# Whole fused block in one raw kernel: GroupNorm, spectral convolution, causal attention and top-2 expert FFN on five hand-synchronised engines

A Trainium2 kernel in raw Bass, reviewed for correctness before it was run.

## The reference

~~~python
import numpy as np
import jax
import jax.numpy as jnp
def _softmax(x, axis=-1):
    return jax.nn.softmax(x, axis=axis)
def _gelu(x):
    return jax.nn.gelu(x, approximate=True)
def _silu(x):
    return jax.nn.silu(x)
def _sigmoid(x):
    return jax.nn.sigmoid(x)
def _layernorm(x, axis=-1, eps=1e-05):
    m = jnp.mean(x, axis=axis, keepdims=True)
    v = jnp.var(x, axis=axis, keepdims=True)
    return (x - m) / jnp.sqrt(v + eps)
def _scatter_add(tgt, idx, src, axis=0):
    return tgt.at[idx].add(src)
def _segment_sum(src, seg, n):
    return jax.ops.segment_sum(src, seg, n)
kernel_name = 'mk_conv_attn_hybrid_d2_conv_nhwc1024_r4_ac42e3'
def setup_inputs(seed: int=0):
    np.random.seed(seed)
    _w = jnp.asarray
    def _rec_inputs():
        import jax
        import jax.numpy as jnp
        _gk = jax.random.key(seed)
        x = -7.109e-05 + 0.9999 * jax.random.normal(jax.random.fold_in(_gk, 1), (16, 16, 16, 256), jnp.float32)
        return x
    x = _rec_inputs()
    def _L0_conv_setup():
        import jax, jax.numpy as jnp
        import numpy as np
        import math
        B, T, IN_CH, OUT_CH, L = (16, 16, 16, 16, 256)
        MODES = 16
        HEADS = 4
        MIDCH = 32
        C_CONST = 1.0
        def timestep_embedding(t, dim):
            half = dim // 2
            freqs = jnp.exp(-math.log(10000.0) * jnp.arange(half, dtype=jnp.float32) / half)
            args = t[:, None] * freqs[None, :]
            return jnp.concatenate([jnp.sin(args), jnp.cos(args)], axis=-1)
        key = jax.random.key(seed)
        k1, k2, k3, k4 = jax.random.split(key, 4)
        scale_w = 1.0 / (IN_CH * OUT_CH)
        scale_e = 1.0 / (MIDCH * MODES)
        x = jax.random.normal(k1, (B, T, IN_CH, L), dtype=jnp.float32)
        t = jax.random.uniform(k2, (T,), dtype=jnp.float32) * 1000.0
        weights1 = scale_w * jax.random.uniform(k3, (IN_CH, OUT_CH, MODES, 2), dtype=jnp.float32)
        ke_weights = scale_e * jax.random.uniform(k4, (HEADS, MIDCH // HEADS, 2 * MODES), dtype=jnp.float32)
        ke_bias = jnp.zeros((1, 1, 2 * MODES), dtype=jnp.float32)
        return {'x': x, 't': t, 'weights1': weights1, 'ke_weights': ke_weights, 'ke_bias': ke_bias}
    _L0_conv_all = _L0_conv_setup()
    _L0_conv_in = {k: v for k, v in _L0_conv_all.items() if k in ('t', 'weights1', 'ke_weights', 'ke_bias')}
    del _L0_conv_all
    def _L1_attn_setup():
        import jax, jax.numpy as jnp
        import numpy as np
        D_MODEL = 256
        key = jax.random.key(seed)
        kx, kq, kk, kv, ko = jax.random.split(key, 5)
        s = 1.0 / np.sqrt(D_MODEL)
        return {'x': jax.random.normal(kx, (4, 1024, D_MODEL), dtype=jnp.float32), 'W_q': jax.random.normal(kq, (D_MODEL, D_MODEL), dtype=jnp.float32) * s, 'W_k': jax.random.normal(kk, (D_MODEL, D_MODEL), dtype=jnp.float32) * s, 'W_v': jax.random.normal(kv, (D_MODEL, D_MODEL), dtype=jnp.float32) * s, 'W_o': jax.random.normal(ko, (D_MODEL, D_MODEL), dtype=jnp.float32) * s}
    _L1_attn_all = _L1_attn_setup()
    _L1_attn_in = {k: v for k, v in _L1_attn_all.items() if k in ('W_q', 'W_k', 'W_v', 'W_o')}
    del _L1_attn_all
    def _L1_ffn_setup():
        import jax, jax.numpy as jnp
        import numpy as np
        B, S, D = (4, 512, 256)
        E, K = (8, 2)
        DFF = 4 * D
        key = jax.random.key(seed)
        k1, k2, k3, k4 = jax.random.split(key, 4)
        x = jax.random.normal(k1, (B, S, D), dtype=jnp.float32)
        router_w = jax.random.normal(k2, (D, E), dtype=jnp.float32) * (1.0 / np.sqrt(D))
        w_fc = jax.random.normal(k3, (E, D, DFF), dtype=jnp.float32) * (1.0 / np.sqrt(D))
        w_proj = jax.random.normal(k4, (E, DFF, D), dtype=jnp.float32) * (1.0 / np.sqrt(DFF))
        return {'x': x, 'router_w': router_w, 'w_fc': w_fc, 'w_proj': w_proj}
    _L1_ffn_all = _L1_ffn_setup()
    _L1_ffn_in = {k: v for k, v in _L1_ffn_all.items() if k in ('router_w', 'w_fc', 'w_proj')}
    del _L1_ffn_all
    return {'x': x, 'L0_conv_t': _L0_conv_in['t'], 'L0_conv_weights1': _L0_conv_in['weights1'], 'L0_conv_ke_weights': _L0_conv_in['ke_weights'], 'L0_conv_ke_bias': _L0_conv_in['ke_bias'], 'L1_attn_W_q': _L1_attn_in['W_q'], 'L1_attn_W_k': _L1_attn_in['W_k'], 'L1_attn_W_v': _L1_attn_in['W_v'], 'L1_attn_W_o': _L1_attn_in['W_o'], 'L1_ffn_router_w': _L1_ffn_in['router_w'], 'L1_ffn_w_fc': _L1_ffn_in['w_fc'], 'L1_ffn_w_proj': _L1_ffn_in['w_proj']}
def reference(x, L0_conv_t, L0_conv_weights1, L0_conv_ke_weights, L0_conv_ke_bias, L1_attn_W_q, L1_attn_W_k, L1_attn_W_v, L1_attn_W_o, L1_ffn_router_w, L1_ffn_w_fc, L1_ffn_w_proj):
    import jax
    import jax.numpy as jnp
    def _L0_conv_ref(x, t, weights1, ke_weights, ke_bias):
        import jax, jax.numpy as jnp
        import numpy as np
        import math
        B, T, IN_CH, OUT_CH, L = (16, 16, 16, 16, 256)
        MODES = 16
        HEADS = 4
        MIDCH = 32
        C_CONST = 1.0
        def timestep_embedding(t, dim):
            half = dim // 2
            freqs = jnp.exp(-math.log(10000.0) * jnp.arange(half, dtype=jnp.float32) / half)
            args = t[:, None] * freqs[None, :]
            return jnp.concatenate([jnp.sin(args), jnp.cos(args)], axis=-1)
        emb = timestep_embedding(t, MIDCH)
        thc = emb.reshape(T, HEADS, MIDCH // HEADS)
        thm = jnp.einsum('thc,hcm->thm', thc, ke_weights)
        thm = jnp.tile(thm, (1, IN_CH // HEADS, 1)) + ke_bias
        wt = thm.reshape(T, IN_CH, MODES, 2)
        w_temb = wt[..., 0] + 1j * wt[..., 1]
        w = weights1[..., 0] + 1j * weights1[..., 1]
        x_ft = jnp.fft.rfft(x, axis=-1)[..., :MODES]
        out = x_ft * w_temb[None]
        out = jnp.einsum('btix,iox->btox', out, w)
        norm = jnp.einsum('tix,iox->tox', jnp.abs(w_temb), jnp.abs(w)) + 1e-12
        norm = jax.nn.relu(norm / C_CONST - 1.0) + 1.0
        out = out / norm[None]
        nf = L // 2 + 1
        out_ft = jnp.zeros((B, T, OUT_CH, nf), dtype=out.dtype).at[..., :MODES].set(out)
        return jnp.fft.irfft(out_ft, n=L, axis=-1)
    def _L1_attn_ref(x, W_q, W_k, W_v, W_o):
        import jax, jax.numpy as jnp
        import numpy as np
        D_MODEL = 256
        B, T, D = x.shape
        q = jnp.einsum('btd,ed->bte', x, W_q)
        k = jnp.einsum('btd,ed->bte', x, W_k)
        v = jnp.einsum('btd,ed->bte', x, W_v)
        scale = 1.0 / jnp.sqrt(jnp.asarray(D, x.dtype))
        scores = jnp.einsum('bqd,bkd->bqk', q, k) * scale
        causal = jnp.tril(jnp.ones((T, T), dtype=bool))
        scores = jnp.where(causal, scores, -jnp.inf)
        att = jax.nn.softmax(scores, axis=-1)
        y = jnp.einsum('bqk,bkd->bqd', att, v)
        out = jnp.einsum('btd,ed->bte', y, W_o)
        return out
    def _L1_ffn_ref(x, router_w, w_fc, w_proj):
        import jax, jax.numpy as jnp
        import numpy as np
        B, S, D = (4, 512, 256)
        E, K = (8, 2)
        DFF = 4 * D
        b, s, d = x.shape
        flat_x = x.reshape(b * s, d)
        router_logits = flat_x @ router_w
        router_probs = jax.nn.softmax(router_logits, axis=-1)
        topk_w, topk_idx = jax.lax.top_k(router_probs, K)
        topk_w = topk_w / jnp.sum(topk_w, axis=-1, keepdims=True)
        combine = jnp.sum(jax.nn.one_hot(topk_idx, E, dtype=flat_x.dtype) * topk_w[..., None], axis=1)
        out = jnp.zeros_like(flat_x)
        for e in range(E):
            h = jax.nn.gelu(flat_x @ w_fc[e], approximate=False)
            out = out + combine[:, e:e + 1] * (h @ w_proj[e])
        return out.reshape(b, s, d)
    def _gn(v, G=32, eps=1e-05):
        B_, H_, W_, C_ = v.shape
        g = v.reshape(B_, H_, W_, G, C_ // G)
        m = jnp.mean(g, axis=(1, 2, 4), keepdims=True)
        s = jnp.var(g, axis=(1, 2, 4), keepdims=True)
        return ((g - m) / jnp.sqrt(s + eps)).reshape(v.shape)
    def _ln_c(v, eps=1e-06):
        m = jnp.mean(v, axis=-1, keepdims=True)
        s = jnp.var(v, axis=-1, keepdims=True)
        return (v - m) / jnp.sqrt(s + eps)
    def _ln_t(v, eps=1e-05):
        m = jnp.mean(v, axis=-1, keepdims=True)
        s = jnp.var(v, axis=-1, keepdims=True)
        return (v - m) / jnp.sqrt(s + eps)
    def _to_tokens(v):
        B_, H_, W_, C_ = v.shape
        return v.reshape(B_, H_ * W_, C_)
    def _from_tokens(t, like):
        return t.reshape(like.shape)
    x = x + _L0_conv_ref(_gn(x), L0_conv_t, L0_conv_weights1, L0_conv_ke_weights, L0_conv_ke_bias)
    t = _to_tokens(x)
    t = t + _L1_attn_ref(_ln_t(t), L1_attn_W_q, L1_attn_W_k, L1_attn_W_v, L1_attn_W_o)
    t = t + _L1_ffn_ref(_ln_t(t), L1_ffn_router_w, L1_ffn_w_fc, L1_ffn_w_proj)
    x = _from_tokens(t, x)
    return x
_drawn_inputs = setup_inputs
def setup_inputs(seed=0):
    import zlib
    import numpy as np
    out = dict(_drawn_inputs(seed))
    spreads = {'L0_conv_ke_bias': (0.0, 0.8)}
    factors = {'L0_conv_t': 43.902, 'L0_conv_weights1': 8.0, 'L0_conv_ke_weights': 200.0}
    for name, (base, spread) in spreads.items():
        noise = np.random.default_rng([zlib.crc32(name.encode()), seed]).standard_normal(out[name].shape)
        drawn = base * np.exp(spread * noise) if base else spread * noise
        out[name] = jnp.asarray(drawn.astype(out[name].dtype))
    for name, factor in factors.items():
        out[name] = (out[name] * factor).astype(out[name].dtype)
    return out
~~~

## The kernel

A first version; none has passed the check yet.

The kernel computes the whole hybrid block in one launch with x resident in SBUF. The Fourier steps become matmuls, W_q/W_k and W_v/W_o are folded into two 256x256 products, and the FFN runs densely over all eight experts with a top-2 weight per token. Attention is software-pipelined over the sixteen batches, and square roots go to GpSimd as `pow` so that ScalarE changes tables rarely. Dependencies between engines are explicit counting semaphores, whose thresholds inside the loops are computed from the loop index.

~~~python
from contextlib import ExitStack
import numpy as np
import concourse.bass as bass
from concourse import mybir
F32 = mybir.dt.float32
ALU = mybir.AluOpType
ACT = mybir.ActivationFunctionType
AX_X = mybir.AxisListType.X
P = 128
B, HT, WI, D = 16, 16, 16, 256
TOK = B * HT * WI
SEQ = HT * WI
NT = TOK // P
DH = D // P
MODES = 16
MC = 2 * MODES
NG = WI * MC // P
HEADS, MIDCH = 4, 32
GN_EPS, LN_EPS = 1e-5, 1e-5
E, DFF = 8, 1024
FC = DFF // P
TT = 512
NTT = TOK // TT
MASKED = -1e30
MAGIC = 1.5 * 2.0 ** 23
TWO_PI = 2.0 * np.pi
PI_LOW = 3.1415925
def two_pi_parts():
    parts, rest = [], TWO_PI
    for _ in range(3):
        step = 2.0 ** (np.floor(np.log2(rest)) - 8)
        parts.append(float(np.floor(rest / step) * step))
        rest -= parts[-1]
    return parts + [float(np.float32(rest))]
def constants():
    l = np.arange(D)
    x = np.arange(MODES)
    angle = 2 * np.pi * np.outer(l, x) / D
    dft = np.stack([np.cos(angle), -np.sin(angle)], axis=-1).reshape(D, MC)
    weight = np.where(x == 0, 1.0, 2.0)[:, None] / D
    idft = np.stack([np.cos(angle.T) * weight, -np.sin(angle.T) * weight], axis=1).reshape(MC, D)
    same_mode = np.repeat(np.repeat(np.eye(MODES), 2, 0), 2, 1)
    c, c2 = np.arange(MC)[:, None] % 2, np.arange(MC)[None, :] % 2
    sign_r = np.where((c == 1) & (c2 == 0), -1.0, 1.0)
    sign_i = np.where((c == 0) & (c2 == 1), 1.0, -1.0)
    masks = np.stack([same_mode * sign_r, same_mode * sign_i, same_mode * (c == 0)], axis=1)
    masks = np.tile(masks, (4, 1, 1))
    q, k = np.arange(P)[:, None], np.arange(P)[None, :]
    causal = np.concatenate([np.zeros((P, P)), np.where(k <= q, 0.0, MASKED)], axis=1)
    half = MIDCH // 2
    steps = -np.float32(np.log(10000.0)) * np.arange(half, dtype=np.float32) / np.float32(half)
    freqs = np.exp(steps.astype(np.float64)).astype(np.float32)
    angles = np.stack([np.tile(freqs, 2), np.repeat([1.0, 0.0], half), np.repeat([0.0, 1.0], half)], axis=1)
    f = np.float32
    return {
        "c_dft": dft.astype(f), "c_idft": idft.astype(f), "c_masks": masks.astype(f),
        "c_causal": causal.astype(f), "c_ident": np.eye(P, dtype=f),
        "c_group": np.kron(np.eye(P // 8), np.full((8, 8), 1 / 8)).astype(f),
        "c_angles": angles.astype(f),
    }
def hybrid_block(nc, x_tok_d, x_ch_d, t_d, mixr_w_d, mixi_w_d, temb_rw_d, temb_iw_d, bias_d, wq_d, wk_d, wv_d, wo_t_d,
                 router_d, w_fc_d, w_proj_d, c_dft_d, c_idft_d, c_masks_d, c_causal_d, c_ident_d, c_group_d,
                 c_angles_d, out_d):
    with ExitStack() as ctx:
        def sb(name, shape, dt=F32):
            return ctx.enter_context(nc.sbuf_tensor(name, shape, dt))
        def ps(name):
            return ctx.enter_context(nc.psum_tensor(name, [P, 512], F32))
        def sem(name):
            return ctx.enter_context(nc.semaphore(name))
        x = sb("x", [P, NT, D])
        xc = sb("xc", [P, DH, TOK])
        ident = sb("ident", [P, P])
        causal = sb("causal", [P, SEQ])
        dft = sb("dft", [P, DH, MC])
        idft = sb("idft", [MC, D])
        masks = sb("masks", [P, 3, MC])
        group = sb("group", [P, P])
        angles = sb("angles", [MIDCH, 3])
        wq, wk, wv, wo_t = (sb(n, [P, DH, D]) for n in ("wq", "wk", "wv", "wo_t"))
        router = sb("router", [P, DH, E])
        mixr_w = sb("mixr_w", [P, NG, WI, 2])
        mixi_w = sb("mixi_w", [P, NG, WI, 2])
        mix_r = sb("mix_r", [P, NG, WI, MODES, 2])
        mix_i = sb("mix_i", [P, NG, WI, MODES, 2])
        mix_abs = sb("mix_abs", [P, NG, WI, MODES, 2])
        sq = sb("sq", [P, NG * WI, 2])
        wabs = sb("wabs", [P, NG * WI])
        temb_rw = sb("temb_rw", [MIDCH, P])
        temb_iw = sb("temb_iw", [MIDCH, P])
        bias = sb("bias", [P, 2])
        t_row = sb("t_row", [MIDCH, HT])
        ang = sb("ang", [MIDCH, 4, HT])
        emb = sb("emb", [MIDCH, HT])
        temb = sb("temb", [P, 2, HT])
        tsq = sb("tsq", [P, 2, HT])
        tabs = sb("tabs", [P, HT])
        inv = sb("inv", [P, NG * HT])
        gst = sb("gst", [P, 8, 6])
        gmv = sb("gmv", [P, 8, 2])
        ggm = sb("ggm", [P, 8, 2])
        gtmp = sb("gtmp", [P, 3, 8])
        zr = sb("zr", [P, NG, B, HT])
        zi = sb("zi", [P, NG, B, HT])
        spec = sb("spec", [MC, TOK])
        qk_w = sb("qk_w", [P, DH, D])
        vo_w = sb("vo_w", [P, DH, D])
        spec_b = sb("spec_b", [MC, SEQ])
        st1, st2 = sb("st1", [P, 2, 6]), sb("st2", [P, 2, 6])
        mv1, mv2 = sb("mv1", [P, 2, 2]), sb("mv2", [P, 2, 2])
        rs1, rs2 = sb("rs1", [P, 2]), sb("rs2", [P, 2])
        xn = sb("xn", [P, 2, D])
        xn2 = sb("xn2", [P, 2, D])
        xn_t = sb("xn_t", [P, DH, SEQ])
        xn2_t = sb("xn2_t", [P, DH, SEQ])
        g_t = sb("g_t", [P, DH, SEQ])
        v_b = sb("v_b", [P, 2, D])
        s_b = sb("s_b", [P, 3 * P])
        p_b = sb("p_b", [P, 3 * P])
        p_t = sb("p_t", [P, 3 * P])
        nmax = sb("nmax", [P, 2])
        rsum = sb("rsum", [P, 2])
        rinv = sb("rinv", [P, 2])
        logits = sb("logits", [P, NT, E])
        hot = sb("hot", [P, 4, NT, E])
        top = sb("top", [P, 4, NT])
        combine = sb("combine", [P, NT, E])
        fc = sb("fc", [P, DH, DFF])
        proj = sb("proj", [P, FC, D])
        h = sb("h", [P, FC, TT])
        psT1, psT2, psG, psV, psS, psP, psO, psI = banks = [ps(n) for n in (
            "psT1", "psT2", "psG", "psV", "psS", "psP", "psO", "psI")]
        ld_emb, ld_xc, ld_x, ld_qkvo, ld_gn, ld_conv, ld_attn = (
            sem(n) for n in ("ld_emb", "ld_xc", "ld_x", "ld_qkvo", "ld_gn", "ld_conv", "ld_attn"))
        emb_step, emb_ready, sin_ready, temb_mm, temb_step, temb_ready = (
            sem(n) for n in ("emb_step", "emb_ready", "sin_ready", "temb_mm", "temb_step", "temb_ready"))
        mix_built, wabs_step, wabs_ready, norm_mm, inv_step, inv_ready = (
            sem(n) for n in ("mix_built", "wabs_step", "wabs_ready", "norm_mm", "inv_step", "inv_ready"))
        qkvo_mm, qkvo_ready = sem("qkvo_mm"), sem("qkvo_ready")
        gn_step, gn_stats, gn_mm, gn_done = (sem(n) for n in ("gn_step", "gn_stats", "gn_mm", "gn_done"))
        dft_mm, z_ready, mix_mm, spec_ready = (sem(n) for n in ("dft_mm", "z_ready", "mix_mm", "spec_ready"))
        spec_copied, idft_mm, x1_ready, ln1_step, xn_ready = (
            sem(n) for n in ("spec_copied", "idft_mm", "x1_ready", "ln1_step", "xn_ready"))
        t1_mm, xnt_ready, g_mm, gt_ready, v_mm, v_ready, s_mm = (
            sem(n) for n in ("t1_mm", "xnt_ready", "g_mm", "gt_ready", "v_mm", "v_ready", "s_mm"))
        s_masked, nmax_ready, probs_ready, pt_mm, pt_ready, pv_mm, rinv_ready = (
            sem(n) for n in ("s_masked", "nmax_ready", "probs_ready", "pt_mm", "pt_ready", "pv_mm", "rinv_ready"))
        x2_ready, ln2_step, xn2_ready, t2_mm, xn2t_ready, r_mm, logits_ready, xn2t_kept = (
            sem(n) for n in ("x2_ready", "ln2_step", "xn2_ready", "t2_mm", "xn2t_ready", "r_mm", "logits_ready", "xn2t_kept"))
        csel_ready, top_exp = sem("csel_ready"), sem("top_exp")
        power, power_ready = sb("power", [P, 2, NG * WI]), sem("power_ready")
        gn_rs, rs1_ready, rs2_ready = sem("gn_rs"), sem("rs1_ready"), sem("rs2_ready")
        csel = sb("csel", [P, 4])
        rank = sb("rank", [P, NT, E])
        top_step, ld_w, up_mm, h_ready, down_mm, added, out_done = (
            sem(n) for n in ("top_step", "ld_w", "up_mm", "h_ready", "down_mm", "added", "out_done"))
        block = ctx.enter_context(nc.Block())
        @block.sync
        def _(sp):
            sp.dma_start(t_row[:, :], t_d.rearrange("(a t) -> a t", a=1).broadcast_to([MIDCH, HT])).then_inc(ld_emb, 16)
            sp.dma_start(angles[:, :], c_angles_d).then_inc(ld_emb, 16)
            sp.dma_start(temb_rw[:, :], temb_rw_d).then_inc(ld_emb, 16)
            sp.dma_start(temb_iw[:, :], temb_iw_d).then_inc(ld_emb, 16)
            sp.dma_start(bias[:, :], bias_d).then_inc(ld_emb, 16)
            sp.dma_start(group[:, :], c_group_d).then_inc(ld_gn, 16)
            for c in range(4):
                n = TOK // 4
                sp.dma_start(xc[:, :, c * n:(c + 1) * n],
                             x_ch_d.rearrange("(h p) n -> p h n", p=P)[:, :, c * n:(c + 1) * n]).then_inc(ld_xc, 16)
            sp.dma_start(x[:, :, :], x_tok_d.rearrange("(n p) d -> p n d", p=P)).then_inc(ld_x, 16)
            with sp.Fori(0, E) as e:
                sp.wait_ge(down_mm, e * (4 * NTT))
                sp.dma_start(fc[:, :, :], w_fc_d[bass.ds(e, 1)].rearrange("a (h p) f -> p (a h) f", p=P)).then_inc(ld_w, 16)
                sp.dma_start(proj[:, :, :], w_proj_d[bass.ds(e, 1)].rearrange("a (c p) d -> p (a c) d", p=P)).then_inc(ld_w, 16)
            sp.wait_ge(added, E * NTT * 4)
            sp.dma_start(out_d.rearrange("(n p) d -> p n d", p=P), x[:, :, :]).then_inc(out_done, 16)
            sp.wait_ge(out_done, 16)
        @block.gpsimd
        def _(pool):
            nc.gpsimd.memset(power[:, 0, :], 0.5).then_inc(power_ready, 1)
            nc.gpsimd.memset(power[:, 1, :], -0.5).then_inc(power_ready, 1)
            pool.wait_ge(power_ready, 2)
            pool.wait_ge(ld_conv, 16 * 4)
            for src, dst, m in ((mixr_w, mix_r, 0), (mixi_w, mix_i, 1)):
                for g in range(NG):
                    nc.gpsimd.tensor_tensor(
                        dst[:, g], src[:, g].unsqueeze(2).broadcast_to([P, WI, MODES, 2]),
                        masks[:, m].rearrange("p (a x c) -> p a x c", a=1, c=2).broadcast_to([P, WI, MODES, 2]),
                        ALU.mult).then_inc(mix_built, 1)
            pool.wait_ge(wabs_step, 2)
            nc.gpsimd.tensor_tensor(wabs[:, :], wabs[:, :], power[:, 0, :], ALU.pow).then_inc(wabs_ready, 1)
            pool.wait_ge(wabs_ready, 1)
            for g in range(NG):
                nc.gpsimd.tensor_tensor(
                    mix_abs[:, g], wabs[:, g * WI:(g + 1) * WI].rearrange("p (o x c) -> p o x c", x=1, c=1).broadcast_to([P, WI, MODES, 2]),
                    masks[:, 2].rearrange("p (a x c) -> p a x c", a=1, c=2).broadcast_to([P, WI, MODES, 2]),
                    ALU.mult).then_inc(mix_built, 1)
            pool.wait_ge(temb_step, 4)
            nc.gpsimd.tensor_tensor(tabs[:, :], tabs[:, :], power[:, 0, 0:HT], ALU.pow).then_inc(temb_ready, 1)
            with pool.Fori(0, 4) as c:
                pool.wait_ge(gn_step, c * 7 + 7)
                nc.gpsimd.tensor_tensor(gtmp[:, 2, :], gtmp[:, 2, :], power[:, 1, 0:8], ALU.pow).then_inc(gn_rs, 1)
            def rsqrt(b, rs, step, ready):
                pool.wait_ge(step, b * 5 + 5)
                nc.gpsimd.tensor_tensor(rs[:, :], rs[:, :], power[:, 1, 0:2], ALU.pow).then_inc(ready, 1)
            def copy_spec(b):
                pool.wait_ge(idft_mm, b)
                nc.gpsimd.tensor_copy(spec_b[:, :], spec[:, bass.ds(b * SEQ, SEQ)]).then_inc(spec_copied, 1)
            ln1, ln2 = (rs1, ln1_step, rs1_ready), (rs2, ln2_step, rs2_ready)
            pool.wait_ge(spec_ready, WI)
            nc.gpsimd.tensor_copy(spec_b[:, :], spec[:, 0:SEQ]).then_inc(spec_copied, 1)
            copy_spec(1)
            rsqrt(0, *ln1)
            copy_spec(2)
            rsqrt(1, *ln1)
            with pool.Fori(2, B - 1) as k:
                copy_spec(k + 1)
                rsqrt(k, *ln1)
                rsqrt(k - 2, *ln2)
            rsqrt(B - 1, *ln1)
            rsqrt(B - 3, *ln2)
            rsqrt(B - 2, *ln2)
            rsqrt(B - 1, *ln2)
        @block.scalar
        def _(act):
            act.dma_start(mixr_w[:, :, :, :], mixr_w_d).then_inc(ld_conv, 16)
            act.dma_start(mixi_w[:, :, :, :], mixi_w_d).then_inc(ld_conv, 16)
            act.dma_start(masks[:, :, :], c_masks_d).then_inc(ld_conv, 16)
            act.dma_start(dft[:, :, :], c_dft_d.rearrange("(h p) m -> p h m", p=P)).then_inc(ld_conv, 16)
            for dst, src in ((wq, wq_d), (wk, wk_d), (wv, wv_d), (wo_t, wo_t_d)):
                act.dma_start(dst[:, :, :], src.rearrange("(h p) d -> p h d", p=P)).then_inc(ld_qkvo, 16)
            act.dma_start(ident[:, :], c_ident_d).then_inc(ld_attn, 16)
            act.dma_start(idft[:, :], c_idft_d).then_inc(ld_attn, 16)
            act.dma_start(causal[:, :], c_causal_d).then_inc(ld_attn, 16)
            act.dma_start(router[:, :, :], router_d.rearrange("(h p) e -> p h e", p=P)).then_inc(ld_attn, 16)
            act.wait_ge(emb_ready, 1)
            nc.scalar.activation(emb[:, :], ang[:, 0, :], ACT.Sin).then_inc(sin_ready, 1)
            for w, bank in ((qk_w, psG), (vo_w, psV)):
                act.wait_ge(qkvo_mm, 1 if w is qk_w else 2)
                nc.scalar.activation(w[:, :, :], bank[:, :], ACT.Copy).then_inc(qkvo_ready, 1)
            def front(b):
                act.wait_ge(t1_mm, b + 1)
                if not isinstance(b, int) or b > 0:
                    act.wait_ge(s_mm, b * 2)
                nc.scalar.activation(xn_t[:, :, :], psT1[:, :], ACT.Copy).then_inc(xnt_ready, 1)
                act.wait_ge(g_mm, b + 1)
                nc.scalar.activation(g_t[:, :, :], psG[:, :], ACT.Copy, scale=float(D) ** -0.5).then_inc(gt_ready, 1)
            def values(b):
                act.wait_ge(v_mm, b + 1)
                if not isinstance(b, int) or b > 0:
                    act.wait_ge(pv_mm, b)
                nc.scalar.activation(v_b[:, :, :], psV[:, :], ACT.Copy).then_inc(v_ready, 1)
            def softmax(b):
                act.wait_ge(nmax_ready, b + 1)
                if not isinstance(b, int) or b > 0:
                    act.wait_ge(pt_mm, b)
                    act.wait_ge(rinv_ready, b)
                nc.scalar.activation(p_b[:, 0:P], s_b[:, 0:P], ACT.Exp, bias=nmax[:, 0:1],
                                     accum_out=rsum[:, 0:1]).then_inc(probs_ready, 1)
                nc.scalar.activation(p_b[:, P:3 * P], s_b[:, P:3 * P], ACT.Exp, bias=nmax[:, 1:2],
                                     accum_out=rsum[:, 1:2]).then_inc(probs_ready, 1)
            front(0)
            values(0)
            softmax(0)
            with act.Fori(1, B) as b:
                front(b)
                values(b)
                softmax(b)
            act.wait_ge(top_step, 12)
            nc.scalar.activation(top[:, 3, :], top[:, 2, :], ACT.Exp).then_inc(top_exp, 1)
            with act.Fori(0, E * NTT) as n:
                for f in range(FC):
                    act.wait_ge(up_mm, n * FC + f + 1)
                    if f == 0:
                        act.wait_ge(down_mm, n * 4)
                    nc.scalar.activation(h[:, f, :], banks[f % 4][:, :], ACT.Gelu).then_inc(h_ready, 1)
        @block.vector
        def _(dve):
            steps = [0]
            def link(ins):
                steps[0] += 1
                ins.then_inc(emb_step, 1)
                dve.wait_ge(emb_step, steps[0])
            v = nc.vector
            def alone(s, value):
                dve.wait_ge(ld_emb, 16 * 5)
                dve.wait_ge(s, value)
            dve.wait_ge(ld_emb, 16 * 5)
            a, turns, near = ang[:, 0, :], ang[:, 1, :], ang[:, 2, :]
            link(v.tensor_scalar(a, t_row[:, :], angles[:, 0:1], None, ALU.mult))
            link(v.tensor_scalar(turns, a, 1 / TWO_PI, MAGIC, ALU.mult, ALU.add))
            link(v.tensor_scalar(turns, turns, MAGIC, None, ALU.subtract))
            for part in two_pi_parts():
                link(v.scalar_tensor_tensor(a, turns, -part, a, ALU.mult, ALU.add))
            link(v.tensor_scalar(a, a, PI_LOW, -PI_LOW, ALU.min, ALU.max))
            link(v.scalar_tensor_tensor(near, a, -1.0, a, ALU.mult, ALU.min))
            link(v.tensor_scalar(near, near, np.pi / 2, angles[:, 2:3], ALU.add, ALU.mult))
            v.scalar_tensor_tensor(a, a, angles[:, 1:2], near, ALU.mult, ALU.add).then_inc(emb_ready, 1)
            dve.wait_ge(ld_conv, 16 * 4)
            flat = mixr_w[:, :, :, :].rearrange("p g o c -> p (g o) c")
            v.tensor_tensor(sq[:, :, :], flat, flat, ALU.mult).then_inc(wabs_step, 1)
            dve.wait_ge(wabs_step, 1)
            v.tensor_tensor(wabs[:, :], sq[:, :, 0], sq[:, :, 1], ALU.add).then_inc(wabs_step, 1)
            dve.wait_ge(temb_mm, 1)
            for c in range(2):
                v.tensor_scalar(temb[:, c, :], psT1[:, c * HT:(c + 1) * HT], bias[:, c:c + 1], None,
                                ALU.add).then_inc(temb_step, 1)
            dve.wait_ge(temb_step, 2)
            v.tensor_tensor(tsq[:, :, :], temb[:, :, :], temb[:, :, :], ALU.mult).then_inc(temb_step, 1)
            dve.wait_ge(temb_step, 3)
            v.tensor_tensor(tabs[:, :], tsq[:, 0, :], tsq[:, 1, :], ALU.add).then_inc(temb_step, 1)
            dve.wait_ge(norm_mm, 1)
            v.tensor_scalar(inv[:, :], psI[:, 0:NG * HT], 1e-12, 1.0, ALU.add, ALU.max).then_inc(inv_step, 1)
            dve.wait_ge(inv_step, 1)
            v.reciprocal(inv[:, :], inv[:, :]).then_inc(inv_ready, 1)
            PER = 7
            with dve.Fori(0, 4) as c:
                alone(ld_xc, c * 16 + 16)
                tiles = [(b, hh) for b in range(4) for hh in range(DH)]
                for j, (b, hh) in enumerate(tiles):
                    ins = v.bn_stats(gst[:, j, :], xc[:, hh, bass.ds(c * 1024 + b * SEQ, SEQ)])
                ins.then_inc(gn_step, 1)
                alone(gn_step, c * PER + 1)
                for j in range(8):
                    ins = v.bn_aggr(gmv[:, j, :], gst[:, j, :])
                ins.then_inc(gn_step, 1)
                dve.wait_ge(gn_step, c * PER + 2)
                mean, var = gmv[:, :, 0], gmv[:, :, 1]
                v.tensor_tensor(gtmp[:, 0, :], mean, mean, ALU.mult).then_inc(gn_step, 1)
                dve.wait_ge(gn_step, c * PER + 3)
                v.tensor_tensor(var, var, gtmp[:, 0, :], ALU.add).then_inc(gn_stats, 1)
                dve.wait_ge(gn_mm, c + 1)
                v.tensor_copy(ggm[:, :, :], psT2[:, 0:16]).then_inc(gn_step, 1)
                dve.wait_ge(gn_step, c * PER + 4)
                v.tensor_tensor(gtmp[:, 1, :], ggm[:, :, 0], ggm[:, :, 0], ALU.mult).then_inc(gn_step, 1)
                dve.wait_ge(gn_step, c * PER + 5)
                v.tensor_tensor(gtmp[:, 2, :], ggm[:, :, 1], gtmp[:, 1, :], ALU.subtract).then_inc(gn_step, 1)
                dve.wait_ge(gn_step, c * PER + 6)
                v.tensor_scalar(gtmp[:, 2, :], gtmp[:, 2, :], GN_EPS, None, ALU.add).then_inc(gn_step, 1)
                dve.wait_ge(gn_rs, c + 1)
                for j, (b, hh) in enumerate(tiles):
                    at = xc[:, hh, bass.ds(c * 1024 + b * SEQ, SEQ)]
                    v.tensor_scalar(at, at, ggm[:, j, 0:1], gtmp[:, 2, j:j + 1], ALU.subtract,
                                    ALU.mult).then_inc(gn_done, 1)
            dve.wait_ge(temb_ready, 1)
            for g in range(NG):
                dve.wait_ge(dft_mm, g + 1)
                for z, c in ((zr, 0), (zi, 1)):
                    v.tensor_tensor(z[:, g, :, :], banks[g][:, 0:B * HT],
                                    temb[:, c:c + 1, :].broadcast_to([P, B, HT]), ALU.mult).then_inc(z_ready, 1)
            dve.wait_ge(inv_ready, 1)
            for o in range(WI):
                og, j = o // 4, o % 4
                if j == 0:
                    dve.wait_ge(mix_mm, og + 1)
                rows = slice(32 * j, 32 * j + 32)
                v.tensor_tensor(spec[:, :].rearrange("p (b t o) -> p b t o", b=B, o=WI)[:, :, :, o],
                                banks[4 + og][rows, 0:B * HT],
                                inv[rows, og * HT:(og + 1) * HT].unsqueeze(1).broadcast_to([32, B, HT]),
                                ALU.mult).then_inc(spec_ready, 1)
            def norm(b, rows, st, mv, rs, outs, step, rs_ready, ready):
                for s in range(2):
                    v.bn_stats(st[:, s, :], rows[:, s, :]).then_inc(step, 1)
                alone(step, b * 5 + 2)
                for s in range(2):
                    v.bn_aggr(mv[:, s, :], st[:, s, :]).then_inc(step, 1)
                dve.wait_ge(step, b * 5 + 4)
                v.tensor_scalar(rs[:, :], mv[:, :, 1], LN_EPS, None, ALU.add).then_inc(step, 1)
                dve.wait_ge(rs_ready, b + 1)
                for s in range(2):
                    v.tensor_scalar(outs[:, s, :], rows[:, s, :], mv[:, s, 0:1], rs[:, s:s + 1],
                                    ALU.subtract, ALU.mult).then_inc(ready, 1)
            def tiles_of(b):
                return x[:, bass.ds(b * 2, 2), :]
            def conv_out(b, first=False):
                dve.wait_ge(idft_mm, b + 1)
                v.tensor_tensor(tiles_of(b), psI[:, :], tiles_of(b), ALU.add).then_inc(x1_ready, 1)
                alone(x1_ready, b + 1)
                if not first:
                    dve.wait_ge(t1_mm, b)
                norm(b, tiles_of(b), st1, mv1, rs1, xn, ln1_step, rs1_ready, xn_ready)
            def mask_and_max(b, first=False):
                dve.wait_ge(s_mm, b * 2 + 1)
                if not first:
                    dve.wait_ge(probs_ready, b * 2)
                v.tensor_tensor(s_b[:, 0:P], psS[:, 0:P], causal[:, P:2 * P], ALU.add).then_inc(s_masked, 1)
                dve.wait_ge(s_mm, b * 2 + 2)
                v.tensor_tensor(s_b[:, P:3 * P], psS[:, P:3 * P], causal[:, :], ALU.add).then_inc(s_masked, 1)
                dve.wait_ge(s_masked, b * 2 + 2)
                v.tensor_reduce(nmax[:, 0:1], s_b[:, 0:P], AX_X, ALU.max, negate=True)
                v.tensor_reduce(nmax[:, 1:2], s_b[:, P:3 * P], AX_X, ALU.max, negate=True).then_inc(nmax_ready, 1)
            def probs_out(b):
                dve.wait_ge(pt_mm, b + 1)
                v.tensor_copy(p_t[:, :], psP[:, 0:3 * P]).then_inc(pt_ready, 1)
                dve.wait_ge(probs_ready, b * 2 + 2)
                v.reciprocal(rinv[:, :], rsum[:, :]).then_inc(rinv_ready, 1)
            def attn_out(b, first=False):
                dve.wait_ge(pv_mm, b + 1)
                dve.wait_ge(rinv_ready, b + 1)
                rows = tiles_of(b)
                for s in range(2):
                    v.scalar_tensor_tensor(rows[:, s, :], psO[:, s * D:(s + 1) * D], rinv[:, s:s + 1], rows[:, s, :],
                                           ALU.mult, ALU.add).then_inc(x2_ready, 1)
                alone(x2_ready, b * 2 + 2)
                if not first:
                    dve.wait_ge(t2_mm, b)
                norm(b, rows, st2, mv2, rs2, xn2, ln2_step, rs2_ready, xn2_ready)
            def router_in(b, first=False):
                dve.wait_ge(t2_mm, b + 1)
                if not first:
                    dve.wait_ge(r_mm, b)
                v.tensor_copy(xn2_t[:, :, :], psT2[:, :]).then_inc(xn2t_ready, 1)
                dve.wait_ge(xn2t_ready, b + 1)
                v.tensor_copy(xc[:, :, bass.ds(b * SEQ, SEQ)], xn2_t[:, :, :]).then_inc(xn2t_kept, 1)
            def logits_out(b):
                dve.wait_ge(r_mm, b + 1)
                v.tensor_copy(logits[:, bass.ds(b * 2, 2), :], psP[:, 3 * P:3 * P + 2 * E]).then_inc(logits_ready, 1)
            dve.wait_ge(ld_x, 16)
            dve.wait_ge(ld_attn, 16 * 4)
            conv_out(0, True)
            conv_out(1)
            mask_and_max(0, True)
            probs_out(0)
            conv_out(2)
            attn_out(0, True)
            mask_and_max(1)
            router_in(0, True)
            logits_out(0)
            probs_out(1)
            conv_out(3)
            attn_out(1)
            mask_and_max(2)
            with dve.Fori(3, B - 1) as k:
                router_in(k - 2)
                logits_out(k - 2)
                probs_out(k - 1)
                conv_out(k + 1)
                attn_out(k - 1)
                mask_and_max(k)
            router_in(B - 3)
            logits_out(B - 3)
            probs_out(B - 2)
            attn_out(B - 2)
            mask_and_max(B - 1)
            router_in(B - 2)
            logits_out(B - 2)
            probs_out(B - 1)
            attn_out(B - 1)
            router_in(B - 1)
            logits_out(B - 1)
            stp = [0]
            def then(ins):
                stp[0] += 1
                ins.then_inc(top_step, 1)
                dve.wait_ge(top_step, stp[0])
            dve.wait_ge(logits_ready, B)
            for e in range(E):
                ins = v.memset(rank[:, :, e], float(E - e))
            then(ins)
            def wide(a):
                return a.unsqueeze(2).broadcast_to([P, NT, E])
            l1 = logits[:, :, :]
            for n in range(2):
                best, key, one, cand = top[:, n, :], top[:, 2, :], hot[:, n], hot[:, 2]
                then(v.tensor_reduce(best, l1, AX_X, ALU.max))
                then(v.tensor_tensor(cand, l1, wide(best), ALU.is_equal))
                then(v.tensor_tensor(cand, cand, rank[:, :, :], ALU.mult))
                then(v.tensor_reduce(key, cand, AX_X, ALU.max))
                then(v.tensor_tensor(one, cand, wide(key), ALU.is_equal))
                if n == 0:
                    then(v.scalar_tensor_tensor(hot[:, 3], one, -3e38, l1, ALU.mult, ALU.add))
                    l1 = hot[:, 3]
            then(v.tensor_tensor(top[:, 2, :], top[:, 1, :], top[:, 0, :], ALU.subtract))
            dve.wait_ge(top_exp, 1)
            then(v.tensor_scalar(top[:, 0, :], top[:, 3, :], 1.0, None, ALU.add))
            then(v.reciprocal(top[:, 0, :], top[:, 0, :]))
            then(v.tensor_tensor(top[:, 1, :], top[:, 3, :], top[:, 0, :], ALU.mult))
            then(v.tensor_tensor(hot[:, 0], hot[:, 0], wide(top[:, 0, :]), ALU.mult))
            then(v.tensor_tensor(hot[:, 1], hot[:, 1], wide(top[:, 1, :]), ALU.mult))
            then(v.tensor_tensor(combine[:, :, :], hot[:, 0], hot[:, 1], ALU.add))
            with dve.Fori(0, E) as e:
                with dve.Fori(0, NTT) as m:
                    for s in range(4):
                        dve.wait_ge(down_mm, (e * NTT + m) * 4 + s + 1)
                        row = x[:, bass.ds(m * 4 + s, 1), :].rearrange("p a d -> p (a d)")
                        v.tensor_copy(csel[:, s:s + 1], combine[:, bass.ds(m * 4 + s, 1), bass.ds(e, 1)].rearrange("p a d -> p (a d)")).then_inc(csel_ready, 1)
                        dve.wait_ge(csel_ready, (e * NTT + m) * 4 + s + 1)
                        v.scalar_tensor_tensor(row, banks[4 + s][:, 0:D], csel[:, s:s + 1], row, ALU.mult, ALU.add).then_inc(added, 1)
        @block.tensor
        def _(pe):
            mm = nc.tensor.matmul
            pe.wait_ge(ld_qkvo, 16 * 4)
            for w, m, bank in ((wq, wk, psG), (wv, wo_t, psV)):
                for a in range(DH):
                    for e in range(DH):
                        ins = mm(bank[:, a * D:(a + 1) * D], w[:, e, a * P:(a + 1) * P], m[:, e, :],
                                 start=(e == 0), stop=(e == DH - 1))
                ins.then_inc(qkvo_mm, 1)
            pe.wait_ge(ld_emb, 16 * 5)
            pe.wait_ge(sin_ready, 1)
            mm(psT1[:, 0:HT], temb_rw[:, :], emb[:, :], start=True, stop=True)
            mm(psT1[:, HT:2 * HT], temb_iw[:, :], emb[:, :], start=True, stop=True).then_inc(temb_mm, 1)
            pe.wait_ge(mix_built, 3 * NG)
            pe.wait_ge(temb_ready, 1)
            for og in range(NG):
                for g in range(NG):
                    ins = mm(psI[:, og * HT:(og + 1) * HT],
                             mix_abs[:, g, og * 4:(og + 1) * 4].rearrange("p o x c -> p (o x c)"), tabs[:, :],
                             start=(g == 0), stop=(g == NG - 1))
            ins.then_inc(norm_mm, 1)
            pe.wait_ge(ld_gn, 16)
            with pe.Fori(0, 4) as c:
                pe.wait_ge(gn_stats, c + 1)
                mm(psT2[:, 0:16], group[:, :], gmv[:, :, :], start=True, stop=True).then_inc(gn_mm, 1)
            pe.wait_ge(ld_conv, 16 * 4)
            pe.wait_ge(gn_done, NT)
            pe.wait_ge(qkvo_ready, 2)
            for g in range(NG):
                for j in range(4):
                    for hh in range(DH):
                        ins = mm(banks[g][32 * j:32 * j + 32, 0:B * HT], dft[:, hh, :],
                                 xc[:, hh, :].rearrange("p (n i) -> p i n", i=WI)[:, 4 * g + j, :],
                                 start=(hh == 0), stop=(hh == DH - 1))
                ins.then_inc(dft_mm, 1)
            pe.wait_ge(inv_ready, 1)
            for og in range(NG):
                for g in range(NG):
                    for n, (w, z) in enumerate(((mix_r, zr), (mix_i, zi))):
                        if og == 0:
                            pe.wait_ge(z_ready, 2 * g + n + 1)
                        ins = mm(banks[4 + og][:, 0:B * HT],
                                 w[:, g, og * 4:(og + 1) * 4].rearrange("p o x c -> p (o x c)"),
                                 z[:, g].rearrange("p b t -> p (b t)"), start=(g == 0 and n == 0),
                                 stop=(g == NG - 1 and n == 1))
                ins.then_inc(mix_mm, 1)
            pe.wait_ge(ld_attn, 16 * 4)
            def idft_of(b, first=False):
                pe.wait_ge(spec_copied, b + 1)
                if not first:
                    pe.wait_ge(x1_ready, b)
                for s in range(2):
                    ins = mm(psI[:, s * D:(s + 1) * D], spec_b[:, s * P:(s + 1) * P], idft[:, :], start=True, stop=True)
                ins.then_inc(idft_mm, 1)
            def transposes(b, rows, bank, ready, done):
                pe.wait_ge(ready, b * 2 + 2)
                for hh in range(DH):
                    for s in range(2):
                        ins = nc.tensor.transpose(bank[:, hh * SEQ + s * P:hh * SEQ + (s + 1) * P],
                                                  rows[:, s, hh * P:(hh + 1) * P], ident[:, :])
                ins.then_inc(done, 1)
            def project(b, first=False):
                pe.wait_ge(xnt_ready, b + 1)
                if not first:
                    pe.wait_ge(gt_ready, b)
                for a in range(DH):
                    for hh in range(DH):
                        ins = mm(psG[:, a * SEQ:(a + 1) * SEQ], qk_w[:, hh, a * P:(a + 1) * P], xn_t[:, hh, :],
                                 start=(hh == 0), stop=(hh == DH - 1))
                ins.then_inc(g_mm, 1)
                if not first:
                    pe.wait_ge(v_ready, b)
                for s in range(2):
                    for hh in range(DH):
                        ins = mm(psV[:, s * D:(s + 1) * D], xn_t[:, hh, s * P:(s + 1) * P], vo_w[:, hh, :],
                                 start=(hh == 0), stop=(hh == DH - 1))
                ins.then_inc(v_mm, 1)
            def route(b, first=False):
                pe.wait_ge(xn2t_ready, b + 1)
                if not first:
                    pe.wait_ge(logits_ready, b)
                for s in range(2):
                    for hh in range(DH):
                        ins = mm(psP[:, 3 * P + s * E:3 * P + (s + 1) * E], xn2_t[:, hh, s * P:(s + 1) * P],
                                 router[:, hh, :], start=(hh == 0), stop=(hh == DH - 1))
                ins.then_inc(r_mm, 1)
            def scores(b, first=False):
                pe.wait_ge(gt_ready, b + 1)
                if not first:
                    pe.wait_ge(s_masked, b * 2)
                for s in range(2):
                    for hh in range(DH):
                        ins = mm(psS[:, s * P:(2 * s + 1) * P], g_t[:, hh, s * P:(s + 1) * P],
                                 xn_t[:, hh, 0:(s + 1) * P], start=(hh == 0), stop=(hh == DH - 1))
                    ins.then_inc(s_mm, 1)
            def probs_t(b, first=False):
                pe.wait_ge(probs_ready, b * 2 + 2)
                if not first:
                    pe.wait_ge(pt_ready, b)
                for n in range(3):
                    ins = nc.tensor.transpose(psP[:, n * P:(n + 1) * P], p_b[:, n * P:(n + 1) * P], ident[:, :])
                ins.then_inc(pt_mm, 1)
            def attend(b, first=False):
                pe.wait_ge(pt_ready, b + 1)
                pe.wait_ge(v_ready, b + 1)
                if not first:
                    pe.wait_ge(x2_ready, b * 2)
                mm(psO[:, 0:D], p_t[:, 0:P], v_b[:, 0, :], start=True, stop=True)
                mm(psO[:, D:2 * D], p_t[:, P:2 * P], v_b[:, 0, :], start=True, stop=False)
                mm(psO[:, D:2 * D], p_t[:, 2 * P:3 * P], v_b[:, 1, :], start=False, stop=True).then_inc(pv_mm, 1)
            t1 = (xn, psT1, xn_ready, t1_mm)
            t2 = (xn2, psT2, xn2_ready, t2_mm)
            idft_of(0, True)
            transposes(0, *t1)
            project(0, True)
            idft_of(1)
            scores(0, True)
            transposes(1, *t1)
            project(1)
            probs_t(0, True)
            idft_of(2)
            attend(0, True)
            scores(1)
            transposes(2, *t1)
            transposes(0, *t2)
            project(2)
            route(0, True)
            probs_t(1)
            idft_of(3)
            attend(1)
            scores(2)
            with pe.Fori(3, B - 1) as k:
                transposes(k, *t1)
                transposes(k - 2, *t2)
                project(k)
                route(k - 2)
                probs_t(k - 1)
                idft_of(k + 1)
                attend(k - 1)
                scores(k)
            transposes(B - 1, *t1)
            transposes(B - 3, *t2)
            project(B - 1)
            route(B - 3)
            probs_t(B - 2)
            attend(B - 2)
            scores(B - 1)
            transposes(B - 2, *t2)
            route(B - 2)
            probs_t(B - 1)
            attend(B - 1)
            transposes(B - 1, *t2)
            route(B - 1)
            pe.wait_ge(logits_ready, B)
            pe.wait_ge(x2_ready, 2 * B)
            pe.wait_ge(xn2t_kept, B)
            with pe.Fori(0, E) as e:
                with pe.Fori(0, NTT) as m:
                    pe.wait_ge(ld_w, e * 32 + 32)
                    for f in range(FC):
                        if f >= 4:
                            pe.wait_ge(h_ready, (e * NTT + m) * FC + f - 3)
                        for hh in range(DH):
                            ins = mm(banks[f % 4][:, :], fc[:, hh, f * P:(f + 1) * P], xc[:, hh, bass.ds(m * TT, TT)],
                                     start=(hh == 0), stop=(hh == DH - 1))
                        ins.then_inc(up_mm, 1)
                    pe.wait_ge(h_ready, (e * NTT + m) * FC + FC)
                    for s in range(4):
                        pe.wait_ge(added, (e * NTT + m) * 4)
                        for f in range(FC):
                            ins = mm(banks[4 + s][:, 0:D], h[:, f, s * P:(s + 1) * P], proj[:, f, :],
                                     start=(f == 0), stop=(f == FC - 1))
                        ins.then_inc(down_mm, 1)
def laid_out(i):
    f = {n: np.asarray(a) for n, a in i.items()}
    flat = f["x"].reshape(TOK, D)
    w = f["L0_conv_weights1"]
    swapped = w[..., ::-1]
    mixr = np.stack([w, swapped], axis=3)
    mixi = np.stack([swapped, w], axis=3)
    def rows(a):
        return np.ascontiguousarray(a.transpose(0, 2, 3, 1, 4).reshape(NG, P, WI, 2).transpose(1, 0, 2, 3))
    ke = f["L0_conv_ke_weights"]
    temb_w = []
    for c in range(2):
        full = np.zeros((HEADS, MIDCH // HEADS, HEADS, MODES, 2), ke.dtype)
        for hd in range(HEADS):
            full[hd, :, hd] = ke[hd, :, c::2, None]
        temb_w.append(full.reshape(MIDCH, P))
    kb = f["L0_conv_ke_bias"].reshape(MODES, 2)
    bias = np.broadcast_to(kb[None, :, None, :], (4, MODES, 2, 2)).reshape(P, 2)
    return {
        "x_tok": flat, "x_ch": flat.T, "t": f["L0_conv_t"], "mixr_w": rows(mixr), "mixi_w": rows(mixi),
        "temb_rw": temb_w[0], "temb_iw": temb_w[1], "bias": bias, "wq": f["L1_attn_W_q"], "wk": f["L1_attn_W_k"],
        "wv": f["L1_attn_W_v"], "wo_t": f["L1_attn_W_o"].T, "router": f["L1_ffn_router_w"],
        "w_fc": f["L1_ffn_w_fc"], "w_proj": f["L1_ffn_w_proj"],
    }
def kernel(**inputs):
    import concourse.bacc as bacc
    from concourse.bass_utils import run_bass_kernel_spmd
    nc = bacc.Bacc("TRN2", target_bir_lowering=False, num_devices=1)
    arrays, args = {}, []
    for name, a in {**laid_out(inputs), **constants()}.items():
        a = np.ascontiguousarray(a)
        arrays["in_" + name] = a
        args.append(nc.dram_tensor("in_" + name, a.shape, mybir.dt.from_np(a.dtype), kind="ExternalInput").ap())
    args.append(nc.dram_tensor("out", (TOK, D), F32, kind="ExternalOutput").ap())
    hybrid_block(nc, *args)
    r = run_bass_kernel_spmd(nc, [arrays], core_ids=[0])
    return r.results[0]["out"].reshape(B, HT, WI, D)
~~~

## The check

The check is the build for the chip, then a run in the instruction-level simulator with its race detector on. The run must end, and the outputs must be finite and agree with the reference within bounds. The ways it can end:

A. it passes
B. a data race: two accesses to the same memory (SBUF, PSUM or DRAM) that nothing orders, a PSUM bank conflict among them
C. a semaphore race: a wait that different increments can meet, or an increment or clear that is not ordered with a wait and can change what the wait sees
D. deadlock or hang: instructions wait on each other for ever, whether the build finds the cycle, the simulator stops, or the run times out
E. NaN or inf turns up in an output or on the way
F. wrong values: finite, but they differ from the reference by more than the check allows
G. a read of memory that was never written or still holds another tile's data, or an access out of bounds
H. the build refuses the kernel: no space, an operand or instruction that the hardware rules do not allow, or a check of the builder such as low-precision accumulation
I. the chip stops the program with an error

## The review, before the run

**Space.** SBUF comes to about 190 KiB per partition against roughly 208 usable. PSUM uses exactly eight banks. About 70 semaphores are used.

**Softmax hand-off in the router (least trusted).** ScalarE does `act.wait_ge(top_step, 12)` and then reads `top[:, 2, :]` for the Exp. Counting the `then(...)` calls on VectorE:
- The `rank` memsets give 1.
- Round n=0 gives five plus the masking `scalar_tensor_tensor`, reaching 7.
- Round n=1 gives five more, reaching 12.
- The subtract that produces `top[:, 2, :]` is number 13.

The wait is therefore met by the second `is_equal`, one step early. At that point `top[:, 2, :]` still holds `key`, a rank between 1 and 8. VectorE's write of the difference and ScalarE's read are unordered. The later `dve.wait_ge(top_exp, 1)` does not help. This is a data race whatever the timing.

**psS.** `scores` increments `s_mm` after each half, and both halves lie in one bank: columns 0:128, then 128:384. `mask_and_max` waits for `s_mm` at `b * 2 + 1` and reads `psS[:, 0:P]`. Meanwhile PE may be writing `psS[:, P:3P]` on the same partitions. The Trainium skill's PSUM page says a TensorE write and a VectorE access to one bank and quadrant collide even at disjoint columns. Nothing orders the pair, and it is reached before the router tail.

**psP.** It holds the probability transposes (0:384) and the router logits (384:400). After `route(k - 2)`, PE enters `probs_t(k - 1)`, which waits for `probs_ready` and `pt_ready` but not for `logits_ready`. `logits_out(k - 2)` can be reading the bank at that moment. This is the same class of conflict.

**ld_xc.** Four chunk DMAs share one semaphore, and VectorE waits for `c * 16 + 16` with all four in flight. Per the skill's DMA page, engines finish independently, so the count of 16 can mix pieces of several DMAs. A detector that does not treat one queue as ordered would report a semaphore race here, earlier than anything above. All other load semaphores are awaited at their full total, except `ld_w`, whose next loads SP holds back until `down_mm` reaches `e * 32`.

**Checked and found safe**
- GroupNorm: seven `gn_step` increments per trip match `PER = 7`, and `gn_done` reaches 32. `gmv` and `psT2` are reused only after `gn_mm` and the `ggm` copy.
- Convolution banks: `temb_ready`, `gn_done`, `qkvo_ready`, `z_ready` (8), `inv_ready`, `mix_mm` and `spec_ready` cover each reuse. `spec_ready` (16) precedes the first `spec_b` copy.
- LayerNorm: five steps per batch match `b * 5 + 5`. GpSimd's order of `ln1`, `ln2` and `copy_spec` follows VectorE's pipeline.
- Attention buffers: `xn_t` and `g_t` wait for `s_mm`, `v_b` for `pv_mm`, `p_b` for `pt_mm`, and `rsum` for `rinv_ready`. `s_b` and `nmax` wait for `probs_ready`.
- Deadlock: prologue, `Fori(3, B - 1)` and tail were walked on all engines, and no cycle was found.
- FFN: `up_mm` and `h_ready` run to 512, `down_mm` and `added` to 256. Banks 0–3 are freed by `h_ready` and banks 4–7 by `added`. `fc` and `proj` reload only after `down_mm` reaches `e * 32`.
- Algebra: complex signs of `mix_r`/`mix_i`, inverse DFT weights, head tiling, folded weights, causal blocks and top-2 tie-breaking agree with the reference.
- Numerics: the angle reduction uses three 9-bit parts of 2π and a float32 rest, with at most about 6990 turns, so the products with the 9-bit parts are exact. Sin stays inside ±π. The `pow` bases are non-negative, and positive where the exponent is -0.5.
- Uninitialised reads: none found.

**Residual build risk.** Many operands pair `[P, 2, 256]` with `[P, 512]`, such as `tiles_of(b)` with `psI[:, :]`. This builds if the builder compares element counts.

The chunked `ld_xc` wait is the main rival, but the off-by-one wait and the two bank overlaps all point at unordered accesses.

A 1%, B 70%, C 15%, D 2%, E 1%, F 3%, G 1%, H 6%, I 1%

Forecast: B

## The result

The version failed with a semaphore race.

~~~text
SemaphoreRace: DVE (I-1467) waits for semaphore $101 ld_xc >= 16, which can be met by SP (I-58) (incremented it to 16) and also by SP (I-61) (incremented it to 64): on hardware the wait may pass after either.
~~~

## The repair

A later version passed the same check. Against the failing version:

~~~diff
--- before.py
+++ after.py
@@ -130,8 +130,9 @@
         h = sb("h", [P, FC, TT])
         psT1, psT2, psG, psV, psS, psP, psO, psI = banks = [ps(n) for n in (
             "psT1", "psT2", "psG", "psV", "psS", "psP", "psO", "psI")]
-        ld_emb, ld_xc, ld_x, ld_qkvo, ld_gn, ld_conv, ld_attn = (
-            sem(n) for n in ("ld_emb", "ld_xc", "ld_x", "ld_qkvo", "ld_gn", "ld_conv", "ld_attn"))
+        ld_emb, ld_x, ld_qkvo, ld_gn, ld_conv, ld_attn = (
+            sem(n) for n in ("ld_emb", "ld_x", "ld_qkvo", "ld_gn", "ld_conv", "ld_attn"))
+        ld_xc = [sem(f"ld_xc{c}") for c in range(4)]
         emb_step, emb_ready, sin_ready, temb_mm, temb_step, temb_ready = (
             sem(n) for n in ("emb_step", "emb_ready", "sin_ready", "temb_mm", "temb_step", "temb_ready"))
         mix_built, wabs_step, wabs_ready, norm_mm, inv_step, inv_ready = (
@@ -166,7 +167,7 @@
             for c in range(4):
                 n = TOK // 4
                 sp.dma_start(xc[:, :, c * n:(c + 1) * n],
-                             x_ch_d.rearrange("(h p) n -> p h n", p=P)[:, :, c * n:(c + 1) * n]).then_inc(ld_xc, 16)
+                             x_ch_d.rearrange("(h p) n -> p h n", p=P)[:, :, c * n:(c + 1) * n]).then_inc(ld_xc[c], 16)
             sp.dma_start(x[:, :, :], x_tok_d.rearrange("(n p) d -> p n d", p=P)).then_inc(ld_x, 16)
             with sp.Fori(0, E) as e:
                 sp.wait_ge(down_mm, e * (4 * NTT))
@@ -241,7 +242,7 @@
             def front(b):
                 act.wait_ge(t1_mm, b + 1)
                 if not isinstance(b, int) or b > 0:
-                    act.wait_ge(s_mm, b * 2)
+                    act.wait_ge(s_mm, b)
                 nc.scalar.activation(xn_t[:, :, :], psT1[:, :], ACT.Copy).then_inc(xnt_ready, 1)
                 act.wait_ge(g_mm, b + 1)
                 nc.scalar.activation(g_t[:, :, :], psG[:, :], ACT.Copy, scale=float(D) ** -0.5).then_inc(gt_ready, 1)
@@ -266,7 +267,7 @@
                 front(b)
                 values(b)
                 softmax(b)
-            act.wait_ge(top_step, 12)
+            act.wait_ge(top_step, 13)
             nc.scalar.activation(top[:, 3, :], top[:, 2, :], ACT.Exp).then_inc(top_exp, 1)
             with act.Fori(0, E * NTT) as n:
                 for f in range(FC):
@@ -283,6 +284,7 @@
                 dve.wait_ge(emb_step, steps[0])
             v = nc.vector
             def alone(s, value):
+                value = value if isinstance(value, int) else dve.snap(value)
                 dve.wait_ge(ld_emb, 16 * 5)
                 dve.wait_ge(s, value)
             dve.wait_ge(ld_emb, 16 * 5)
@@ -314,13 +316,13 @@
             dve.wait_ge(inv_step, 1)
             v.reciprocal(inv[:, :], inv[:, :]).then_inc(inv_ready, 1)
             PER = 7
-            with dve.Fori(0, 4) as c:
-                alone(ld_xc, c * 16 + 16)
+            for c in range(4):
+                dve.wait_ge(ld_xc[c], 16)
                 tiles = [(b, hh) for b in range(4) for hh in range(DH)]
                 for j, (b, hh) in enumerate(tiles):
-                    ins = v.bn_stats(gst[:, j, :], xc[:, hh, bass.ds(c * 1024 + b * SEQ, SEQ)])
+                    ins = v.bn_stats(gst[:, j, :], xc[:, hh, c * 1024 + b * SEQ:c * 1024 + (b + 1) * SEQ])
                 ins.then_inc(gn_step, 1)
-                alone(gn_step, c * PER + 1)
+                dve.wait_ge(gn_step, c * PER + 1)
                 for j in range(8):
                     ins = v.bn_aggr(gmv[:, j, :], gst[:, j, :])
                 ins.then_inc(gn_step, 1)
@@ -339,7 +341,7 @@
                 v.tensor_scalar(gtmp[:, 2, :], gtmp[:, 2, :], GN_EPS, None, ALU.add).then_inc(gn_step, 1)
                 dve.wait_ge(gn_rs, c + 1)
                 for j, (b, hh) in enumerate(tiles):
-                    at = xc[:, hh, bass.ds(c * 1024 + b * SEQ, SEQ)]
+                    at = xc[:, hh, c * 1024 + b * SEQ:c * 1024 + (b + 1) * SEQ]
                     v.tensor_scalar(at, at, ggm[:, j, 0:1], gtmp[:, 2, j:j + 1], ALU.subtract,
                                     ALU.mult).then_inc(gn_done, 1)
             dve.wait_ge(temb_ready, 1)
@@ -380,11 +382,10 @@
                     dve.wait_ge(t1_mm, b)
                 norm(b, tiles_of(b), st1, mv1, rs1, xn, ln1_step, rs1_ready, xn_ready)
             def mask_and_max(b, first=False):
-                dve.wait_ge(s_mm, b * 2 + 1)
+                dve.wait_ge(s_mm, b + 1)
                 if not first:
                     dve.wait_ge(probs_ready, b * 2)
                 v.tensor_tensor(s_b[:, 0:P], psS[:, 0:P], causal[:, P:2 * P], ALU.add).then_inc(s_masked, 1)
-                dve.wait_ge(s_mm, b * 2 + 2)
                 v.tensor_tensor(s_b[:, P:3 * P], psS[:, P:3 * P], causal[:, :], ALU.add).then_inc(s_masked, 1)
                 dve.wait_ge(s_masked, b * 2 + 2)
                 v.tensor_reduce(nmax[:, 0:1], s_b[:, 0:P], AX_X, ALU.max, negate=True)
@@ -414,7 +415,7 @@
                 v.tensor_copy(xc[:, :, bass.ds(b * SEQ, SEQ)], xn2_t[:, :, :]).then_inc(xn2t_kept, 1)
             def logits_out(b):
                 dve.wait_ge(r_mm, b + 1)
-                v.tensor_copy(logits[:, bass.ds(b * 2, 2), :], psP[:, 3 * P:3 * P + 2 * E]).then_inc(logits_ready, 1)
+                v.tensor_copy(logits[:, bass.ds(b * 2, 2), :], psT2[:, 0:2 * E]).then_inc(logits_ready, 1)
             dve.wait_ge(ld_x, 16)
             dve.wait_ge(ld_attn, 16 * 4)
             conv_out(0, True)
@@ -541,8 +542,10 @@
                 for s in range(2):
                     ins = mm(psI[:, s * D:(s + 1) * D], spec_b[:, s * P:(s + 1) * P], idft[:, :], start=True, stop=True)
                 ins.then_inc(idft_mm, 1)
-            def transposes(b, rows, bank, ready, done):
+            def transposes(b, rows, bank, ready, done, bank_read, first=False):
                 pe.wait_ge(ready, b * 2 + 2)
+                if not first:
+                    pe.wait_ge(bank_read, b)
                 for hh in range(DH):
                     for s in range(2):
                         ins = nc.tensor.transpose(bank[:, hh * SEQ + s * P:hh * SEQ + (s + 1) * P],
@@ -566,11 +569,9 @@
                 ins.then_inc(v_mm, 1)
             def route(b, first=False):
                 pe.wait_ge(xn2t_ready, b + 1)
-                if not first:
-                    pe.wait_ge(logits_ready, b)
                 for s in range(2):
                     for hh in range(DH):
-                        ins = mm(psP[:, 3 * P + s * E:3 * P + (s + 1) * E], xn2_t[:, hh, s * P:(s + 1) * P],
+                        ins = mm(psT2[:, s * E:(s + 1) * E], xn2_t[:, hh, s * P:(s + 1) * P],
                                  router[:, hh, :], start=(hh == 0), stop=(hh == DH - 1))
                 ins.then_inc(r_mm, 1)
             def scores(b, first=False):
@@ -581,7 +582,7 @@
                     for hh in range(DH):
                         ins = mm(psS[:, s * P:(2 * s + 1) * P], g_t[:, hh, s * P:(s + 1) * P],
                                  xn_t[:, hh, 0:(s + 1) * P], start=(hh == 0), stop=(hh == DH - 1))
-                    ins.then_inc(s_mm, 1)
+                ins.then_inc(s_mm, 1)
             def probs_t(b, first=False):
                 pe.wait_ge(probs_ready, b * 2 + 2)
                 if not first:
@@ -597,10 +598,10 @@
                 mm(psO[:, 0:D], p_t[:, 0:P], v_b[:, 0, :], start=True, stop=True)
                 mm(psO[:, D:2 * D], p_t[:, P:2 * P], v_b[:, 0, :], start=True, stop=False)
                 mm(psO[:, D:2 * D], p_t[:, 2 * P:3 * P], v_b[:, 1, :], start=False, stop=True).then_inc(pv_mm, 1)
-            t1 = (xn, psT1, xn_ready, t1_mm)
-            t2 = (xn2, psT2, xn2_ready, t2_mm)
+            t1 = (xn, psT1, xn_ready, t1_mm, xnt_ready)
+            t2 = (xn2, psT2, xn2_ready, t2_mm, logits_ready)
             idft_of(0, True)
-            transposes(0, *t1)
+            transposes(0, *t1, True)
             project(0, True)
             idft_of(1)
             scores(0, True)
@@ -611,7 +612,7 @@
             attend(0, True)
             scores(1)
             transposes(2, *t1)
-            transposes(0, *t2)
+            transposes(0, *t2, True)
             project(2)
             route(0, True)
             probs_t(1)
~~~

## Which parts matter

Each of these was run through the same check:

- only the part of the repair at lines 244 to 286 (from `act.wait_ge(s_mm, b * 2)`) of the failing version: failed with a semaphore race, as before
- only the part of the repair at lines 383 to 417 (from `dve.wait_ge(s_mm, b * 2 + 1)`) of the failing version: failed with a semaphore race, as before
- the repair without its part at lines 244 to 286 (from `act.wait_ge(s_mm, b * 2)`) of the failing version: deadlocked ("DeadlockException: Deadlock detected! / simulate(): machine quiescent with 10 timeline(s) still parked — deadlock: /   core 0 I-1138: parked on SemWait { wait: SyncWait { sync_type: semaphore, id: 138, ant_name: Some("xnt_ready"), wait_mode: sem_ge_imm, wait_value: Some(2), wait_reg: None }, receive_overhead_ns: 12 }")
- the repair without its part at lines 383 to 417 (from `dve.wait_ge(s_mm, b * 2 + 1)`) of the failing version: deadlocked ("DeadlockException: Deadlock detected! / simulate(): machine quiescent with 15 timeline(s) still parked — deadlock: /   core 0 I-1143: parked on SemWait { wait: SyncWait { sync_type: semaphore, id: 138, ant_name: Some("xnt_ready"), wait_mode: sem_ge_imm, wait_value: Some(2), wait_reg: None }, receive_overhead_ns: 12 }")

## Why

**The fault.** SP issues four loads of `xc` back to back, one per quarter of the tokens. Each ends in `.then_inc(ld_xc, 16)`, and no wait stands between them. VectorE consumes them one by one with `alone(ld_xc, c * 16 + 16)` inside `dve.Fori(0, 4)`.

The thresholds are 16, 32, 48 and 64. The last is the full total, so it proves that all four loads have landed. The other three assume that the loads finish in the order they were issued, and nothing in the code makes that so.

**The message.** The reported wait is `>= 16`, which is `c * 16 + 16` at c = 0, the first trip. In the simulated order SP (I-58) brought the counter to 16 and SP (I-61) brought it to 64, so these are the first and the last of the four increments. With all four loads in flight, increments from the later loads can help meet the same wait before the first load has finished. VectorE could then run `bn_stats` on columns 0 to 1023 before all of them had landed. The counter value does not say which load is complete.

**What removes it.** Three groups of lines work together:
- `ld_xc = [sem(f"ld_xc{c}") for c in range(4)]` gives each load its own counter.
- `.then_inc(ld_xc[c], 16)` on SP makes each counter receive exactly one increment of 16.
- `dve.wait_ge(ld_xc[c], 16)` names the load that the trip needs.

A Python list needs a Python index, so `dve.Fori(0, 4)` becomes `range(4)` and the `bass.ds` slices become plain ones. The `gn_step`, `gn_stats` and `gn_done` counts per trip do not change. This is a cure: only the intended load can meet each wait.

**What the runs of parts show.** The part at lines 244 to 286 alone, and the part at 383 to 417 alone, both failed with a semaphore race as before. Neither changes the increments of `ld_xc` or the thresholds waited for. The repair without either of these parts keeps the `ld_xc` change, and each such run ended in a deadlock instead of this message.

Those deadlocks come from splitting another change. The repair increments `s_mm` once per `scores` instead of twice, and both parts hold waits adjusted to that.
- Without 244 to 286, ScalarE's `front(1)` still waits for `s_mm` to reach 2. PE has passed `scores(0)`, which gave 1, and is parked in `project(1)` on `xnt_ready` 2. `front(1)` would supply that increment. `scores(1)`, which would raise `s_mm`, comes after `project(1)` on PE.
- Without 383 to 417, VectorE's `mask_and_max(0)` waits for `s_mm` 2. ScalarE's `softmax(0)` waits for `nmax_ready` from that call, and `front(1)` comes after `softmax(0)`. PE is again in `project(1)` on `xnt_ready` 2, ahead of `scores(1)`.

**Not part of this fault.** The rest of the repair concerns other places:
- The single `s_mm` increment keeps VectorE out of `psS` until both halves are written.
- `top_step` 13 waits for the subtract that writes `top[:, 2, :]`.
- The router logits move from `psP` to `psT2`. `transposes` gains a wait on `logits_ready` for that bank.
- The added `xnt_ready` wait for `psT1` repeats what `project(b - 1)` already waits for on PE.
- `alone` now calls `dve.snap(value)`.

**Not settled.** No run has the `ld_xc` lines alone. Whether the checker would then report `psS`, `psP` or `top_step`, and which first, was not run. Whether `snap` was needed is not shown either, because its part was removed only together with the `s_mm` change.

## On a chip

Yes, it can do harm. The Trainium skill's page on DMA says that the engines serving one transfer finish independently and each adds 1, and that two DMAs in flight on one semaphore have let a wait pass with some partitions still stale on trn2. Here `bn_stats` could read unloaded `xc`, and by inference from the code a late load could also overwrite columns already normalised in place; no chip run is shown.

## The review in hindsight

The review found the cause but chose letter B and gave C 15%. It described the four loads on one semaphore, the wait `c * 16 + 16`, and counts of 16 made of pieces from several DMAs.

The sentence "A detector that does not treat one queue as ordered would report a semaphore race here, earlier than anything above." turned out true. It left the decisive question as a condition, though the same paragraph had just cited the page that answers it for the chip. Issue on one queue does not order completion, so the threshold is ambiguous.

The step that went wrong came after it. The review had noted that this wait comes first in the run, then weighed the letters by the number of later hazards: "the off-by-one wait and the two bank overlaps all point at unordered accesses". The question was which fault the check reports first, and the one reported is the earliest of those listed: VectorE's first trip over `xc` precedes all of its attention and router code.

Its three other findings name places that the repair also changes. No run above shows the checker reporting them.

## What to carry to other kernels

When several DMAs in flight increment one semaphore, a wait on that semaphore identifies what has landed only if it is for the full total of all of them. To wait for some of the loads, the code can give those loads a separate semaphore, or hold back the later ones with a wait. Where a kernel has several suspected faults, place them in execution order before choosing which will show first. When the number of increments per trip changes, every wait on that semaphore on every engine must be recomputed: leaving out either part that holds an adjusted wait gave a deadlock above.
